# A change to a kernel

A Trainium2 kernel in raw Bass. Each change is traced through the code before it is run; then its result is given, and at the end why.

## The inputs

The reference program's inputs, by name, type and shape:

~~~text
x: float32 [16, 128, 512]
ctx_1024: float32 [16, 128, 256]
fside_BxSx2_0: float32 [16, 128, 2]
L0_xattn_Wq: float32 [512, 512]
L0_xattn_Wkv: float32 [256, 1024]
L0_xattn_Wout: float32 [512, 512]
L0_xattn_bout: float32 [512]
L0_ffn_gate_w: float32 [16, 512]
L0_ffn_bias: float32 [16]
L0_ffn_shared_w1: float32 [352, 512]
L0_ffn_shared_w3: float32 [352, 512]
L0_ffn_shared_w2: float32 [512, 352]
L0_ffn_w1: float32 [16, 352, 512]
L0_ffn_w3: float32 [16, 352, 512]
L0_ffn_w2: float32 [16, 512, 352]
~~~

## The kernel

This version passes the check below. Parts that the changes do not touch are left out, as marked.

~~~python
from contextlib import ExitStack
from math import pi
import concourse.bass as bass
from concourse import mybir
F32 = mybir.dt.float32
F16 = mybir.dt.float16
U32 = mybir.dt.uint32
I32 = mybir.dt.int32
ACT = mybir.ActivationFunctionType
ALU = mybir.AluOpType
AX_X = mybir.AxisListType.X
P = 128
B = 16
DIM, CTX_DIM = 512, 256
KC, KCC = DIM // P, CTX_DIM // P
HEADS, HD = 32, 16
PAIRS = HEADS // 2
STACK = 4 * HD
VW = HD + 1
CH = 4
NCH = HEADS // CH
HALF = HEADS // 2
RING = 4
PLACED = 8
SUB = 2
COUNTED, TABLED = 3, 10
ROT = HD // 2
E, TOPK = 16, 2
INNER = 352
W13 = 2 * INNER
ICH = [(0, P), (P, P), (2 * P, INNER - 2 * P)]
T = B * P
GROUPS = B * TOPK
LEAST = (T * TOPK) // (SUB * P)
TILES = LEAST + E - 1
SUBS = SUB * TILES
SHARED = B // SUB
EPS = 1e-5
SCALE = HD ** -0.5
W_SCALE = 2.0 ** 8
ROUND = float(3 << 22)
class TileSems:
    def __init__(self, sem):
        self.xe_loaded = [sem(f"xe_loaded{n}") for n in range(2)]
        self.xe_gathered = [sem(f"xe_gathered{n}") for n in range(2)]
        self.xeT_done = sem("xeT_done")
# ... lines 47 to 54 left out
        self.y_done = sem("y_done")
        self.y_ready = sem("y_ready")
def build(nc, x, ctxT, pos, wq, wkv, wo, bout, gateT, gbias, s13, s2, e13, e2, out):
    with ExitStack() as stack:
        def sb(name, shape, dt=F32):
            return stack.enter_context(nc.sbuf_tensor(name, shape, dt))
        def ps(name, shape, dt=F32):
            return stack.enter_context(nc.psum_tensor(name, shape, dt))
        def sem(name):
            return stack.enter_context(nc.semaphore(name))
        xn2_dram = nc.dram_tensor("xn2_dram", [T, 2 * DIM], F16, kind="Internal").ap()
        stream = sb("stream", [P, B, DIM])
# ... lines 67 to 78 left out
        before = sb("before", [P, P], F16)
# ... lines 80 to 150 left out
        w13 = sb("w13", [P, 2, KC, W13])
        w2 = sb("w2", [P, 2, len(ICH), DIM])
# ... lines 153 to 159 left out
        def split_in(words):
            at = words.bitcast(F16)
            return (at[:, 0:2 * KC * W13].rearrange("p (a c n) -> p a c n", a=2, c=KC),
                    at[:, 2 * KC * W13:].rearrange("p (a c n) -> p a c n", a=2, c=len(ICH)))
        split = {0: split_in(used_twice[:, 0:each]), 1: split_in(used_twice[:, each:2 * each]),
                 "shared": split_in(used_twice_too[:, 0:each])}
        xe = sb("xe", [P, 2, 2, DIM], F16)
# ... lines 167 to 207 left out
        xn2_stored = sem("xn2_stored"); gate_done = sem("gate_done"); logits_kept = sem("logits_kept")
# ... lines 209 to 212 left out
        w13_loaded = [sem(f"w13_loaded{n}") for n in range(2)]
        w2_loaded = [sem(f"w2_loaded{n}") for n in range(2)]
# ... lines 215 to 217 left out
        sems = TileSems(sem)
        out_stored = sem("out_stored"); y_added = sem("y_added")
        x_t = x.rearrange("b p d -> p b d")
        block = stack.enter_context(nc.Block())
        def later(b, n):
            return not isinstance(b, int) or b >= n
        def pipeline(body, eng, first, last, loop_from, loops, ahead=()):
            def step(b, par):
                def on(d, part, *args):
                    if isinstance(b, int) and b + d == 0 and part in ahead:
                        return
                    if not isinstance(b, int) or 0 <= b + d < B:
                        part(b + d, (par + d) % 2, *args)
                body(b, on)
# ... lines 232 to 238 left out
        def tile_count(eng):
            eng.wait_ge(experts_known, 3)
            return eng.value_load(tiles_in_use[0:1, 0:1], min_val=LEAST, max_val=TILES)
        def pairs(body, eng, ahead=None, halves=False):
            kinds = ["shared"] * SHARED + ["routed"] * TILES + [None] * 2
            parts = [(u,) for u in range(SUB)] if halves else [()]
            def one(*args):
                for part in parts:
                    if ahead:
                        ahead(*args, *part)
                    body(*args, *part)
            def two(r, base):
                for u in range(2):
                    one(r * 2 + (base + u), u, ["routed"] * 3)
            def one_if_used(j, *args):
                for part in parts:
                    if ahead and args[-1][2]:
                        with eng.If(count > j + (1 - SHARED)):
                            ahead(j, *args, *part)
                    body(j, *args, *part)
            def some_if_used(pairs_of):
                first, rest = pairs_of[0], pairs_of[1:]
                with eng.If(count > first[0] - SHARED):
                    one_if_used(*first)
                    if rest:
                        some_if_used(rest)
            for j in range(SHARED + 2):
                one(j, j % 2, kinds[j:j + 3])
            with eng.Fori(0, (LEAST - 4) // 2) as r:
                two(r, SHARED + 2)
            count = tile_count(eng)
            done = SHARED + LEAST - 2
            with eng.Fori(0, (TILES - 1 - LEAST) // 2) as r:
                some_if_used([(r * 2 + (done + u), u, ["routed"] * 3) for u in range(2)])
            some_if_used([(j, j % 2, kinds[j:j + 3]) for j in range(SHARED + TILES - 3, SHARED + TILES)])
            return count
        def split_no(j):
            return j - (SHARED - 2)
        assert SHARED % 2 == 0 and LEAST % 2 == 0 and TILES % 2 == 1
        @block.sync
        def _(sp):
            sp.nop().then_inc(xn2_stored, 16)
            sp.dma_start(stream[:, 0:1, :], x_t[:, 0:1, :]).then_inc(x_early, 16)
            sp.dma_start(wkv_in, wkv.rearrange("(c p) n -> p c n", p=P)).then_inc(w_kv, 16)
# ... lines 283 to 292 left out
            def store_xn2(b, par):
                sp.wait_ge(xn2_lo, b + 1)
                sp.wait_ge(xn2_stored, b * 16 + 16)
                sp.dma_start(xn2_dram[bass.ds(b * P, P)], xn2_parts[:, par].rearrange("p a d -> p (a d)")).then_inc(xn2_stored, 16)
            def load_ctx(b, half):
                if later(b, 2):
                    sp.wait_ge(ctx_lo, b - 1)
                sp.wait_ge(ctx_loaded, b * 16)
                sp.dma_start(ctx_sb[:, half], ctxT[bass.ds(b, 1)].rearrange("o (c p) t -> p (o c) t", p=P)).then_inc(ctx_loaded, 16)
            def step(b, on):
                on(4, load_ctx)
                if isinstance(b, int) and b == B:
                    sp.wait_ge(xn2_stored, 3 * 16)
                    for n in range(2):
                        sp.dma_start(xe[:, n].rearrange("p a d -> p (a d)"), xn2_dram[n * P:(n + 1) * P]).then_inc(sems.xe_loaded[n], 16)
                on(-1, store_xn2)
            load_ctx(2, 0)
            load_ctx(3, 1)
            sp.wait_ge(w_lo, KCC + 2 * KC)
            sp.dma_start(w13[:, 0], s13.rearrange("(c p) n -> p c n", p=P)).then_inc(w_shared, 16)
            sp.dma_start(w2[:, 0, 0:2, :], s2[0:2 * P].rearrange("(c p) n -> p c n", p=P)).then_inc(w_shared, 16)
            sp.dma_start(w2[0:ICH[2][1], 0, 2, :], s2[2 * P:INNER]).then_inc(w_shared, 16)
            pipeline(step, sp, 0, B, 2, (B - 6) // 2)
            sp.wait_ge(xn2_stored, B * 16 + 16)
            def expert_of(j, kept):
                e = sp.value_load(tile_expert_i[0:1, bass.ds(j - SHARED, 1)], min_val=0, max_val=E - 1)
                new = {"cond": sp.value_load(tile_new[0:1, bass.ds(j - SHARED, 1)], min_val=0, max_val=1)} if kept else {}
                return e, new
            def load_weights(j, par):
                e, new = expert_of(j, True)
                done = split_no(j - 2)
                sp.wait_ge(lo13, done * KC)
                sp.dma_start(w13[:, par], e13[bass.ds(e, 1)].rearrange("o (c p) n -> p (o c) n", p=P), **new).then_inc(w13_loaded[par], 16)
                sp.wait_ge(lo2, done * len(ICH))
                sp.dma_start(w2[:, par, 0:2, :], e2[bass.ds(e, 1), 0:2 * P].rearrange("o (c p) n -> p (o c) n", p=P), **new).then_inc(w2_loaded[par], 16)
                sp.dma_start(w2[0:ICH[2][1], par, 2, :], e2[bass.ds(e, 1), 2 * P:INNER].rearrange("o p n -> (o p) n"), **new).then_inc(w2_loaded[par], 16)
            FIRST = SHARED // 2
            def first_weights(n):
                for par in range(2):
                    piece = n - (FIRST + par) * SUB
                    if piece not in range(3):
                        continue
                    if piece == 0:
                        sp.wait_ge(experts_known, 3)
                    e, _ = expert_of(SHARED + par, False)
                    if piece < 2:
                        sp.wait_ge(lo13, KC)
                        c = piece * KC // 2
                        sp.dma_start(w13[:, par, c:c + KC // 2], e13[bass.ds(e, 1), c * P:(c + KC // 2) * P].rearrange("o (c p) n -> p (o c) n", p=P)).then_inc(w13_loaded[par], 16)
                    else:
                        sp.wait_ge(lo2, len(ICH))
                        sp.dma_start(w2[:, par, 0:2, :], e2[bass.ds(e, 1), 0:2 * P].rearrange("o (c p) n -> p (o c) n", p=P)).then_inc(w2_loaded[par], 16)
                        sp.dma_start(w2[0:ICH[2][1], par, 2, :], e2[bass.ds(e, 1), 2 * P:INNER].rearrange("o p n -> (o p) n")).then_inc(w2_loaded[par], 16)
            def load_rows(n, u):
                sp.wait_ge(sems.xeT_done, n - 1)
                sp.dma_start(xe[:, u].rearrange("p a d -> p (a d)"), xn2_dram[n * P:(n + 1) * P]).then_inc(sems.xe_loaded[u], 16)
            def ahead(j, par, kinds):
                if kinds[0] == "routed" and kinds[2]:
                    load_weights(j + 2, par)
            def pair(j, par, kinds):
                if kinds[0] == "shared":
                    for u in range(SUB):
                        n = j * SUB + u
                        if kinds[1] == "shared":
                            load_rows(n + 2, u)
                        first_weights(n)
                        sp.wait_ge(sems.y_ready, n + 1)
                        sp.dma_start(out[n * P:(n + 1) * P], stream[:, n, :]).then_inc(out_stored, 16)
            sp.dma_start(out[T:T + P], stream[:, 0, :]).then_inc(out_stored, 16)
            pairs(pair, sp, ahead=ahead)
            sp.wait_ge(out_stored, (B + 1) * 16)
        @block.tensor
        def _(pe):
            def transpose_rows(rows, done):
                for c in range(KC):
                    mm = pe.transpose(p_tr[:, c, :], rows[:, c * P:(c + 1) * P], ident[:])
                mm.then_inc(done, 1)
            def xn_transpose(b, par):
                pe.wait_ge(ln1_step, b * 4 + 4)
                if later(b, 1):
                    pe.wait_ge(xnT_lo, b)
                if later(b, 3):
                    pe.wait_ge(logits_kept, b - 2)
                transpose_rows(xn, xnT_done)
            PARTS = [(0, 0), (0, 1), (1, 0)]
            def product(to, rows, w, c, last):
                for r_part, w_part in PARTS:
                    mm = pe.matmul(to, rows[:, r_part, c, :], w[:, w_part, c, :],
                                   start=(c == 0 and r_part + w_part == 0), stop=(c == last and r_part == 1))
                return mm
            def project_q(b, par, c):
                if c == 0:
                    pe.wait_ge(xnT_lo, b + 1)
                    if later(b, 1):
                        pe.wait_ge(q_ready, b)
                    else:
                        pe.wait_ge(w_lo, KCC + KC)
                mm = product(p_qk[:, 0:DIM], xnT, wq16, c, KC - 1)
                if c == KC - 1:
                    mm.then_inc(q_done, 1)
            def project_k(b, par, c):
                if c == 0:
                    pe.wait_ge(ctx_lo, b + 1)
                    if later(b, 1):
                        pe.wait_ge(k_ready, b)
                    else:
                        pe.wait_ge(w_lo, KCC)
                mm = product(p_qk[:, DIM:2 * DIM], ctx16[:, par], wkv16[:, :, :, 0:DIM], c, KCC - 1)
                if c == KCC - 1:
                    mm.then_inc(k_done, 1)
            def project_v(b, par, c):
                if c == 0:
                    pe.wait_ge(ctx_lo, b + 1)
                    if later(b, 2):
                        pe.wait_ge(ln2_step, b * 5 - 9)
                    elif later(b, 1):
                        pe.wait_ge(vlo_ready, b)
                mm = product(p_v[:], ctx16[:, par], wkv16[:, :, :, DIM:2 * DIM], c, KCC - 1)
                if c == KCC - 1:
                    mm.then_inc(v_done, 1)
            def stack_transpose(b, par, g):
# ... lines 414 to 419 left out
                elif g == 2:
                    pe.wait_ge(kT_ready[0], b * 2 + 2)
                else:
                    pe.wait_ge(qT_ready, b * 2 + 2)
                for n in range(8):
# ... lines 425 to 443 left out
            def negmax_transpose(b, par):
                pe.wait_ge(max_ready, b * NCH + NCH)
                pe.wait_ge(kT_ready[1], b * 2 + 2)
                pe.transpose(p_st[:, 0, :], negmax[:], ident16[:]).then_inc(negT_done, 1)
            def shifted_scores(b, par, c):
                if c == 0:
                    pe.wait_ge(negT_ready, b + 1)
                if c >= 2:
                    pe.wait_ge(phi_ready, b * NCH + c - 1)
                for n in range(CH):
                    h = CH * c + n
                    to = p_sc[c % 2][:, n * P:(n + 1) * P]
                    pe.matmul(to, kT[:, h // 2, h % 2, :], qT[:, h // 2, :], start=True, stop=False)
                    mm = pe.matmul(to, ident16[:, h:h + 1].broadcast_to([P, P]), negmaxT[:], start=False, stop=True)
                mm.then_inc(shifted, 1)
# ... lines 459 to 474 left out
            def attn_transpose(b, par):
                pe.wait_ge(attn_ready, b * 2 + 2)
                last_xn = B if isinstance(b, int) and b + 3 > B else b + 3
                pe.wait_ge(xnT_lo, last_xn)
                if isinstance(b, int) and b + 3 > B:
                    pe.wait_ge(logits_kept, b)
                transpose_rows(attn, attnT_done)
# ... lines 482 to 493 left out
            def xn2_transpose(b, par):
                pe.wait_ge(ln2_step, b * 5 + 5)
                pe.wait_ge(attnT_lo, b + 1)
                transpose_rows(xn2[:, par], xn2T_done)
            def gate_logits(b, par):
                pe.wait_ge(xn2T_ready, b + 1)
                for c in range(KC):
                    mm = pe.matmul(p_tr[:, 0, 0:E], xn2T[:, c, :], gate_sb[:, c, :], start=(c == 0), stop=(c == KC - 1))
                mm.then_inc(gate_done, 1)
# ... lines 503 to 554 left out
            def rows_transpose(n, u, j, kind):
                if kind == "shared":
                    pe.wait_ge(sems.xe_loaded[u], j * 16 + 16)
                else:
                    pe.wait_ge(sems.xe_gathered[u], (j - (SHARED - 1)) * 16)
                for a in range(2):
                    for c in range(KC):
                        mm = pe.transpose(p_xT[:, a, c, :], xe[:, u, a, c * P:(c + 1) * P], ident16[:])
                mm.then_inc(sems.xeT_done, 1)
            def gate_up(n, u, j, par, kind):
                pe.wait_ge(sems.xeT_ready, n + 1)
                if kind == "routed":
                    pe.wait_ge(lo13, split_no(j) * KC)
                w = split["shared" if kind == "shared" else par][0]
                for p_out, at, done in ((p_g, 0, sems.g_done), (p_u, INNER, sems.u_done)):
                    for c in range(KC):
                        for x_part, w_part in PARTS:
                            mm = pe.matmul(p_out, xeT[:, u, x_part, c, :], w[:, w_part, c, at:at + INNER],
                                           start=(c == 0 and x_part + w_part == 0), stop=(c == KC - 1 and x_part == 1))
                    mm.then_inc(done, 1)
            def hidden_transpose(n):
                pe.wait_ge(sems.hidden_ready, n + 1)
                for c in range(len(ICH)):
                    mm = pe.transpose(p_hT[:, c * P:(c + 1) * P], hidden[:, c * P:(c + 1) * P], ident[:])
                mm.then_inc(sems.hT_done, 1)
            def down(n, u, j, par, kind):
# ... lines 581 to 584 left out
                if kind == "routed":
                    pe.wait_ge(lo2, split_no(j) * len(ICH))
                w = split["shared" if kind == "shared" else par][1]
                for c, (i, k) in enumerate(ICH):
# ... lines 589 to 592 left out
            def count():
                pe.wait_ge(masks_ready, 1)
                pe.matmul(p_st32[:], before[:], mask16[:].rearrange("p g e -> p (g e)"), start=True, stop=False)
                for g in range(GROUPS - 1):
                    rest = GROUPS - 1 - g
                    pe.matmul(p_rank[:, g + 1:GROUPS, :], ones16[:],
                              mask16[:, g:g + 1, :].broadcast_to([P, rest, E]),
                              start=False, stop=(g == GROUPS - 2))
                for g in range(GROUPS):
                    mm = pe.matmul(p_total, ones16[:], mask16[:, g, :], start=(g == 0), stop=(g == GROUPS - 1))
                mm.then_inc(counted, 1)
            def place():
                pe.wait_ge(placed, GROUPS // PLACED + 1)
                for g in range(GROUPS):
                    pe.matmul(p_table, row_is[:, g, :], number_at[:, g].rearrange("p k t -> p (k t)"), start=(g == 0), stop=False)
                    mm = pe.matmul(p_table[:, SUBS:2 * SUBS], row_is[:, g, :], gate_lo_at[:, g, :], start=False, stop=(g == GROUPS - 1))
                mm.then_inc(table_made, 1)
            def pair(j, par, kinds):
                for u in range(SUB):
                    n = j * SUB + u
                    hidden_transpose(n)
                    if u == 0:
                        gate_up(n + 1, 1, j, par, kinds[0])
                    elif kinds[1]:
                        gate_up(n + 1, 0, j + 1, 1 - par, kinds[1])
                    if kinds[1]:
                        rows_transpose(n + 2, u, j + 1, kinds[1])
                    down(n, u, j, par, kinds[0])
                    if kinds[0] == "shared":
                        if n == COUNTED:
                            count()
                        if n == TABLED:
                            place()
# ... lines 626 to 630 left out
            rows_transpose(1, 1, 0, "shared")
            pe.wait_ge(lo13, KC)
            pe.wait_ge(lo2, len(ICH))
            gate_up(0, 0, 0, 0, "shared")
            pairs(pair, pe)
        @block.scalar
        def _(act):
            def xnT_copy(b, par):
                act.wait_ge(xnT_done, b + 1)
                if later(b, 1):
                    act.wait_ge(q_done, b)
                act.copy(xnT[:, 0], p_tr[:]).then_inc(xnT_hi, 1)
            def q_copy(b, par):
                act.wait_ge(q_done, b + 1)
                if later(b, 1):
                    act.wait_ge(rot_step, b * 2 - 1)
                    act.wait_ge(swapped, b * 2)
                act.activation(qk[:, 0:DIM], p_qk[:, 0:DIM], ACT.Copy, scale=1 / W_SCALE).then_inc(q_ready, 1)
            def k_copy(b, par):
                act.wait_ge(k_done, b + 1)
                if later(b, 1):
                    act.wait_ge(rot_step, b * 2 - 1)
                    act.wait_ge(swapped, b * 2)
                act.activation(qk[:, DIM:2 * DIM], p_qk[:, DIM:2 * DIM], ACT.Copy, scale=1 / W_SCALE).then_inc(k_ready, 1)
            def vhi_copy(b, par):
                act.wait_ge(v_done, b + 1)
                if later(b, 2):
                    act.wait_ge(pv_done, b * NCH - NCH)
                act.activation(vhi[:, par, :, 0:HD], p_v[:].rearrange("p (h d) -> p h d", d=HD), ACT.Copy, scale=1 / W_SCALE).then_inc(vhi_ready, 1)
            def hi_copy(b, par):
                act.wait_ge(rot_step, b * 2 + 2)
                if later(b, 1):
                    act.wait_ge(st_done, b * 4)
                act.copy(parts[:, :, 0:HD], rot[:].rearrange("p (h d) -> p h d", d=HD)).then_inc(hi_ready, 1)
            def qT_copy(b, par, half):
                act.wait_ge(st_done, b * 4 + (2 * half + 1))
                if later(b, 1):
                    act.wait_ge(shifted, b * NCH)
                act.copy(qT[:, 8 * half:8 * half + 8, :], p_st[:]).then_inc(qT_ready, 1)
            def kT_copy(b, par):
                act.wait_ge(st_done, b * 4 + 4)
                for a in range(2):
                    rows = slice(a * STACK, (a + 1) * STACK)
                    act.copy(kT[rows, 8:16, a, :], p_st[rows]).then_inc(kT_ready[1], 1)
            def exp(b, par, c):
                act.wait_ge(shifted, b * NCH + c + 1)
                if later(b, 1) or c >= RING:
                    act.wait_ge(plo_ready, b * NCH + c + 1 - RING)
                act.activation(prob[:, c % RING, :], p_sc[c % 2][:], ACT.Exp, scale=SCALE).then_inc(exp_ready, 1)
                if later(b, 1) or c >= RING:
                    act.wait_ge(pv_done, b * NCH + c + 1 - RING)
                act.activation(phi[:, c % RING, :], p_sc[c % 2][:], ACT.Exp, scale=SCALE).then_inc(phi_ready, 1)
            def attnT_copy(b, par):
                act.wait_ge(attnT_done, b + 1)
                if later(b, 1):
                    act.wait_ge(wo_done, b)
                act.copy(attnT[:, 0], p_tr[:]).then_inc(attnT_hi, 1)
            def xn2T_copy(b, par):
                act.wait_ge(xn2T_done, b + 1)
                act.copy(xn2T[:], p_tr[:]).then_inc(xn2T_ready, 1)
            def xn2_high(b, par):
                act.wait_ge(ln2_step, b * 5 + 5)
                if later(b, 1):
                    act.wait_ge(xn2_stored, b * 16)
                act.copy(xn2_parts[:, par, 0], xn2[:, par]).then_inc(xn2_hi, 1)
            def ctx_high(b, par):
                act.wait_ge(ctx_loaded, b * 16 + 16)
                if later(b, 2):
                    act.wait_ge(k_done, b - 1)
                    act.wait_ge(v_done, b - 1)
                act.copy(ctx16[:, par, 0], ctx_sb[:, par]).then_inc(ctx_hi, 1)
            def weights_high(to, rows, chunks, loaded):
                act.wait_ge(loaded, 16)
                for c in range(chunks):
                    act.activation(to[:, 0, c], rows[:, c], ACT.Copy, scale=W_SCALE).then_inc(w_hi, 1)
            def split_shared():
                act.wait_ge(w_shared, 3 * 16)
                act.wait_ge(shifted, B * NCH)
                for c in range(KC):
                    act.activation(split["shared"][0][:, 0, c], w13[:, 0, c], ACT.Copy, scale=W_SCALE).then_inc(hi13, 1)
                for c, (i, k) in enumerate(ICH):
                    act.activation(split["shared"][1][0:k, 0, c], w2[0:k, 0, c], ACT.Copy, scale=W_SCALE).then_inc(hi2, 1)
            def keep_logits(b, par):
                act.wait_ge(gate_done, b + 1)
                act.copy(logits[:, bass.ds(b, 1), :], p_tr[:, 0:1, 0:E]).then_inc(logits_kept, 1)
            weights_high(wkv16, wkv_in, KCC, w_kv)
            ctx_high(0, 0)
# ... lines 718 to 744 left out
                on(1, exp, 0)
                if isinstance(b, int) and b == B - 1:
                    split_shared()
                if isinstance(b, int) and b == -2:
                    weights_high(wo16, wo_in, KC, w_o)
            pipeline(step, act, -3, B, 2, (B - 5) // 2, ahead=[ctx_high, xnT_copy])
            act.wait_ge(logits_kept, B)
            act.activation(score[:], logits[:], ACT.Exp, scale=-1.0).then_inc(gate_exp, 1)
            def xeT_copy(n, u):
                act.wait_ge(sems.xeT_done, n + 1)
                if later(n, 2):
                    act.wait_ge(sems.u_done, n - 1)
                act.copy(xeT[:, u], p_xT).then_inc(sems.xeT_ready, 1)
            def gate_act(n):
                act.wait_ge(sems.g_done, n + 1)
                if later(n, 1):
                    act.wait_ge(sems.hidden_ready, n)
                act.activation(act_g[:], p_g, ACT.Silu, scale=1 / W_SCALE).then_inc(sems.act_ready, 1)
            def hT_high(n):
                act.wait_ge(sems.hT_done, n + 1)
                if later(n, 1):
                    act.wait_ge(sems.y_done, n)
                act.copy(hiddenT[:, 0], p_hT.rearrange("p (c t) -> p c t", t=P)).then_inc(sems.hT_hi, 1)
            def w13_high(j, par, c):
                if c == 0:
                    if isinstance(j, int) and j == SHARED:
                        act.wait_ge(table_made, 1)
                    act.wait_ge(w13_loaded[par], (j - SHARED - par) * 8 + 32)
                    act.wait_ge(sems.u_done, (j - 1) * SUB)
                act.activation(split[par][0][:, 0, c], w13[:, par, c], ACT.Copy, scale=W_SCALE).then_inc(hi13, 1)
            def w2_high(j, par, c):
                if c == 0:
                    act.wait_ge(w2_loaded[par], (j - SHARED - par) * 16 + 32)
                    act.wait_ge(sems.y_done, (j - 1) * SUB)
                k = ICH[c][1]
                act.activation(split[par][1][0:k, 0, c], w2[0:k, par, c], ACT.Copy, scale=W_SCALE).then_inc(hi2, 1)
            xeT_copy(0, 0)
            xeT_copy(1, 1)
            gate_act(0)
            def pair(j, par, kinds):
                n = j * SUB
                split_next = kinds[1] == "routed"
                hT_high(n)
                if split_next:
                    w13_high(j + 1, 1 - par, 0)
                    w13_high(j + 1, 1 - par, 1)
                gate_act(n + 1)
                if split_next:
                    w13_high(j + 1, 1 - par, 2)
                    w13_high(j + 1, 1 - par, 3)
                if kinds[1]:
                    xeT_copy(n + 2, 0)
                hT_high(n + 1)
                if split_next:
                    w2_high(j + 1, 1 - par, 0)
                    w2_high(j + 1, 1 - par, 1)
                if kinds[1]:
                    gate_act(n + 2)
                if split_next:
                    w2_high(j + 1, 1 - par, 2)
                if kinds[1]:
                    xeT_copy(n + 3, 1)
            pairs(pair, act)
        @block.vector
        def _(dve):
            def ln(step, per, at, b, rows, stats, mv, rstd_ready, rstd, to, part):
                base = b * per + at
                if part == "stats":
                    dve.bn_stats(stats[:], rows).then_inc(step, 1)
                    dve.wait_ge(step, base + 1)
                    dve.memset(carrier_dve[:], 0.0)
                    dve.bn_aggr(mv[:], stats[:]).then_inc(step, 1)
                    dve.wait_ge(step, base + 2)
                    dve.tensor_scalar(mv[:, 1:2], mv[:, 1:2], EPS, None, ALU.add).then_inc(step, 1)
                else:
                    dve.wait_ge(rstd_ready, b + 1)
                    dve.tensor_scalar(to, rows, mv[:, 0:1], rstd[:, 0:1], ALU.subtract, ALU.mult).then_inc(step, 1)
            def row(b):
                return stream[:, bass.ds(b, 1), :].rearrange("p o d -> p (o d)")
            def ln1_stats(b, par):
                if not later(b, 2):
                    dve.wait_ge(x_early, b * 16 + 16)
                else:
                    dve.wait_ge(x_late, 16)
                ln(ln1_step, 4, 0, b, row(b), stats1, mv1, rstd1_ready, rstd1, xn[:], "stats")
            def ln1_norm(b, par):
                if later(b, 1):
                    dve.wait_ge(xnT_done, b)
                ln(ln1_step, 4, 0, b, row(b), stats1, mv1, rstd1_ready, rstd1, xn[:], "norm")
            def ln2_stats(b, par):
                dve.wait_ge(ln2_step, b * 5 + 1)
                dve.memset(carrier_dve[:], 0.0)
                ln(ln2_step, 5, 1, b, row(b), stats2, mv2, rstd2_ready, rstd2, xn2[:, par, :], "stats")
            def ln2_norm(b, par):
                if later(b, 2):
                    dve.wait_ge(xn2_lo, b - 1)
                    dve.wait_ge(xn2T_done, b - 1)
                ln(ln2_step, 5, 1, b, row(b), stats2, mv2, rstd2_ready, rstd2, xn2[:, par, :], "norm")
            def xnT_low(b, par):
                dve.wait_ge(xnT_hi, b + 1)
                dve.tensor_tensor(xnT[:, 1], p_tr[:], xnT[:, 0], ALU.subtract).then_inc(xnT_lo, 1)
            def attnT_low(b, par):
                dve.wait_ge(attnT_hi, b + 1)
                dve.tensor_tensor(attnT[:, 1], p_tr[:], attnT[:, 0], ALU.subtract).then_inc(attnT_lo, 1)
            def weights_low(to, rows, chunks, before_them):
                for c in range(chunks):
                    dve.wait_ge(w_hi, before_them + c + 1)
                    dve.scalar_tensor_tensor(to[:, 1, c], rows[:, c], W_SCALE, to[:, 0, c], ALU.mult, ALU.subtract).then_inc(w_lo, 1)
            def residual(b, par):
                dve.wait_ge(wo_done, b + 1)
                dve.wait_ge(bias_added, b + 1)
                dve.scalar_tensor_tensor(row(b), p_v[:], 1 / W_SCALE, row(b), ALU.mult, ALU.add).then_inc(ln2_step, 1)
            def vlo_make(b, par):
                dve.wait_ge(vhi_ready, b + 1)
                dve.scalar_tensor_tensor(vlo[:, par, :, 0:HD], p_v[:].rearrange("p (h d) -> p h d", d=HD), 1 / W_SCALE,
                                         vhi[:, par, :, 0:HD], ALU.mult, ALU.subtract).then_inc(vlo_ready, 1)
            def rotate_cos(b, par):
                dve.wait_ge(q_ready, b + 1)
                dve.wait_ge(k_ready, b + 1)
                if later(b, 1):
                    dve.wait_ge(lo_ready, b)
                c = cos_t[:, bass.ds(b, 1), :].broadcast_to([P, 2 * HEADS, HD])
                dve.tensor_tensor(rot[:].rearrange("p (h d) -> p h d", d=HD), qk[:].rearrange("p (h d) -> p h d", d=HD), c, ALU.mult).then_inc(rot_step, 1)
            def rotate_add(b, par):
                dve.wait_ge(rot_step, b * 2 + 1)
                dve.wait_ge(swapped, b * 2 + 2)
                dve.tensor_tensor(rot[:], rot[:], swp[:], ALU.add).then_inc(rot_step, 1)
            def parts_double(b, par):
                dve.wait_ge(lo_ready, b + 1)
                q, k = parts[:, 0:HEADS], parts[:, HEADS:2 * HEADS]
                dve.tensor_copy(q[:, :, 2 * HD:4 * HD], q[:, :, 0:2 * HD]).then_inc(parts_ready, 1)
                dve.tensor_copy(k[:, :, 2 * HD:3 * HD], k[:, :, HD:2 * HD]).then_inc(parts_ready, 1)
                dve.tensor_copy(k[:, :, 3 * HD:4 * HD], k[:, :, 0:HD]).then_inc(parts_ready, 1)
            def kT_copy(b, par):
                dve.wait_ge(st_done, b * 4 + 2)
                for a in range(2):
                    rows = slice(a * STACK, (a + 1) * STACK)
                    dve.tensor_copy(kT[rows, 0:8, a, :], p_st[rows]).then_inc(kT_ready[0], 1)
            def row_max(b, par, c):
                dve.wait_ge(scored, b * NCH + c + 1)
                if c == 0 and later(b, 1):
                    dve.wait_ge(negT_done, b)
                dve.tensor_reduce(negmax[:, CH * c:CH * c + CH], p_sc[c % 2][:].rearrange("p (h t) -> p h t", t=P),
                                  AX_X, ALU.max, negate=True).then_inc(max_ready, 1)
            def neg_copy(b, par):
                dve.wait_ge(negT_done, b + 1)
                if later(b, 1):
                    dve.wait_ge(shifted, b * NCH)
                dve.tensor_copy(negmaxT[:], p_st[:, 0, :]).then_inc(negT_ready, 1)
# ... lines 894 to 904 left out
            def w2_low(to, par, c):
                k = ICH[c][1]
                dve.scalar_tensor_tensor(to[1][0:k, 1, c], w2[0:k, par, c], W_SCALE, to[1][0:k, 0, c],
                                         ALU.mult, ALU.subtract).then_inc(lo2, 1)
            def w13_low(to, par, c):
                dve.scalar_tensor_tensor(to[0][:, 1, c], w13[:, par, c], W_SCALE, to[0][:, 0, c],
                                         ALU.mult, ALU.subtract).then_inc(lo13, 1)
            def split_shared():
                dve.wait_ge(w_shared, 3 * 16)
                for c in range(KC):
                    dve.wait_ge(hi13, c + 1)
                    w13_low(split["shared"], 0, c)
                for c in range(len(ICH)):
                    dve.wait_ge(hi2, c + 1)
                    w2_low(split["shared"], 0, c)
            dve.wait_ge(x_early, 16)
            ln1_stats(0, 0)
# ... lines 922 to 968 left out
                on(0, neg_copy)
                on(-1, attnT_low)
                if isinstance(b, int) and b == B - 0:
                    split_shared()
                on(1, rotate_cos)
                on(1, rotate_add)
                on(2, ln1_norm)
                on(-1, residual)
                on(3, ln1_stats)
                on(-1, ln2_stats)
                on(1, parts_double)
                on(-1, ln2_norm)
                if isinstance(b, int) and b == -2:
                    weights_low(wo16, wo_in, KC, KCC + KC)
            pipeline(step, dve, -3, B, 3, (B - 6) // 2, ahead=[ln1_stats, ln1_norm, xnT_low])
            def hidden_make(n):
                dve.wait_ge(sems.act_ready, n + 1)
                dve.wait_ge(sems.u_done, n + 1)
                if later(n, 1):
                    dve.wait_ge(sems.hT_done, n)
                dve.tensor_tensor(hidden[:, 0:INNER], p_u, act_g[:], ALU.mult).then_inc(sems.hidden_ready, 1)
            def hT_low(n):
                dve.wait_ge(sems.hT_hi, n + 1)
                dve.tensor_tensor(hiddenT[:, 1], p_hT.rearrange("p (c t) -> p c t", t=P), hiddenT[:, 0], ALU.subtract).then_inc(sems.hT_lo, 1)
            def y_take(n, u, j, par, kind):
                dve.wait_ge(sems.y_done, n + 1)
                if kind == "shared":
                    dve.scalar_tensor_tensor(row(n), p_y[u][:], W_SCALE ** -2, row(n), ALU.mult, ALU.add).then_inc(sems.y_ready, 1)
                else:
                    q = n - B
                    if later(j, SHARED + 2):
                        dve.wait_ge(y_added, (j - (SHARED + 1)) * (SUB * 16))
                    dve.tensor_scalar(ye[:, par, u], p_y[u][:], gate_at[:, bass.ds(q, 1)], None, ALU.mult).then_inc(sems.y_ready, 1)
            hidden_make(0)
            steps = [0]
            def then(ins):
                ins.then_inc(route, 1)
                steps[0] += 1
                dve.wait_ge(route, steps[0])
            def each_e(row_of_e, n):
                return row_of_e.rearrange("p (o e) -> p o e", o=1).broadcast_to([P, n, E])
            def each_sub(t):
                return t[:].rearrange("p (g o) -> p g o", o=1).broadcast_to([P, GROUPS, SUBS])
            def two_best(batches_of):
                for b in batches_of:
                    then(dve.max(best[:, b, :], routing[:, b, :]))
                    then(dve.max_index(best_at[:, b, :], best[:, b, :], routing[:, b, :]))
            def routing_scores():
                dve.wait_ge(gate_exp, 1)
                then(dve.tensor_scalar(score[:], score[:], 1.0, None, ALU.add))
                then(dve.reciprocal(score[:], score[:]))
                then(dve.tensor_tensor(routing[:], score[:], each_e(gbias_sb[:], B), ALU.add))
            def choose():
                then(dve.tensor_copy(chosen[:], best_at[:, :, 0:TOPK]))
                chosen_g = chosen[:].rearrange("p b (k o) -> p (b k) o", o=1)
                then(dve.tensor_tensor(mask[:], each_e(expert_no[:], GROUPS), chosen_g.broadcast_to([P, GROUPS, E]), ALU.is_equal))
                dve.tensor_copy(mask16[:], mask[:]).then_inc(masks_ready, 1)
            def pick():
                s4 = score[:].rearrange("p b (o e) -> p b o e", o=1).broadcast_to([P, B, TOPK, E])
                w4 = work[:].rearrange("p (b k) e -> p b k e", k=TOPK)
                m4 = mask[:].rearrange("p (b k) e -> p b k e", k=TOPK)
                then(dve.tensor_tensor(w4, m4, s4, ALU.mult))
                then(dve.tensor_reduce(picked[:], w4, AX_X, ALU.add))
                then(dve.tensor_reduce(pick_sum[:], picked[:], AX_X, ALU.add))
            def gates_make():
                then(dve.reciprocal(pick_sum[:], pick_sum[:]))
                then(dve.tensor_tensor(gates[:], picked[:], pick_sum[:].rearrange("p (b o) -> p b o", o=1).broadcast_to([P, B, TOPK]),
                                       ALU.mult))
                g = gates[:].rearrange("p b k -> p (b k)")
                then(dve.tensor_scalar(gate_hi[:], g, W_SCALE, None, ALU.mult))
                then(dve.scalar_tensor_tensor(gate_lo[:], g, W_SCALE, gate_hi[:], ALU.mult, ALU.subtract))
            def tiles_make():
                dve.wait_ge(counted, 1)
                rows = SUB * P
                then(dve.tensor_scalar(tiles_of[:], p_total, 1 / rows, (rows - 1) / rows - 0.5 + 0.5 / rows, ALU.mult, ALU.add))
                then(dve.tensor_scalar(tiles_of[:], tiles_of[:], ROUND, -ROUND, ALU.add, ALU.add))
# ... lines 1045 to 1049 left out
                then(dve.tensor_scalar(tile_expert[:], tile_expert[:], float(E - 1), None, ALU.min))
                dve.tensor_copy(tile_expert_i[:], tile_expert[:]).then_inc(experts_known, 1)
                dve.tensor_tensor(tile_new[:, 2:TILES], tile_expert[:, 2:TILES], tile_expert[:, 0:TILES - 2],
                                  ALU.not_equal).then_inc(experts_known, 1)
                dve.tensor_copy(tiles_in_use[:], tiles_end[:, E - 1:E]).then_inc(experts_known, 1)
            def slots_make():
                then(dve.scalar_tensor_tensor(work[:], each_e(first_slot[:], GROUPS), float(SUB * P), p_rank, ALU.mult, ALU.add))
                then(dve.tensor_tensor(work[:], work[:], mask[:], ALU.mult))
                then(dve.tensor_reduce(slot[:], work[:], AX_X, ALU.add))
            def slot_parts():
                then(dve.tensor_scalar(slot_tile[:], slot[:], 1 / P, -0.5 + 0.5 / P, ALU.mult, ALU.add))
                then(dve.tensor_scalar(slot_tile[:], slot_tile[:], ROUND, -ROUND, ALU.add, ALU.add))
                then(dve.scalar_tensor_tensor(slot_row[:], slot_tile[:], float(-P), slot[:], ALU.mult, ALU.add))
            def rows_of(g):
                dve.tensor_tensor(row_is[:, g:g + PLACED], slot_row[:, g:g + PLACED].rearrange("p (g o) -> p g o", o=1).broadcast_to([P, PLACED, P]),
                                  row_no[:].rearrange("p (o t) -> p o t", o=1).broadcast_to([P, PLACED, P]), ALU.is_equal).then_inc(placed, 1)
            def subs_of():
                then(dve.tensor_tensor(in_sub[:], each_sub(slot_tile), tile_no[:].rearrange("p (o t) -> p o t", o=1).broadcast_to([P, GROUPS, SUBS]),
                                       ALU.is_equal))
            def numbers_of():
                then(dve.tensor_tensor(number_at[:, :, 0, :], in_sub[:], each_sub(token_no), ALU.mult))
            def gates_of(part):
                to, of = ((number_at[:, :, 1, :], gate_hi), (gate_lo_at, gate_lo))[part]
                then(dve.tensor_tensor(to, in_sub[:], each_sub(of), ALU.mult))
                if part == 1:
                    dve.nop().then_inc(placed, 1)
            def tables():
                dve.wait_ge(table_made, 1)
                then(dve.tensor_scalar(gate_at[:], p_table[:, SUBS:2 * SUBS], W_SCALE ** -3, None, ALU.mult))
                then(dve.scalar_tensor_tensor(token_at[:], p_table[:, 0:SUBS], 0.0, spare_no[:], ALU.is_equal, ALU.mult))
                then(dve.scalar_tensor_tensor(token_at[:], p_table[:, 0:SUBS], float(T), token_at[:], ALU.add, ALU.add))
                dve.tensor_copy(to_rows[:], token_at[:]).then_inc(table_ready, 1)
                dve.tensor_scalar(from_rows[:], token_at[:], float(T - 1), None, ALU.min).then_inc(table_ready, 1)
# ... lines 1083 to 1094 left out
            def beside(n, part):
                for do, *args in routing_work.get((n, part), ()):
                    do(*args)
            def w13_next(j, par, chunks):
                for c in chunks:
                    dve.wait_ge(hi13, split_no(j) * KC - (KC - 1 - c))
                    w13_low(split[par], par, c)
            def w2_next(j, par, chunks):
                for c in chunks:
                    dve.wait_ge(hi2, split_no(j) * len(ICH) - (len(ICH) - 1 - c))
                    w2_low(split[par], par, c)
            def pair(j, par, kinds):
                for u, split_next, before_hidden, after_hidden in ((0, w13_next, (0, 1), (2, 3)), (1, w2_next, (0, 1), (2,))):
                    n = j * SUB + u
                    hT_low(n)
                    if kinds[1] == "routed":
                        split_next(j + 1, 1 - par, before_hidden)
                    if kinds[0] == "shared":
                        beside(n, 0)
                    if u == 0 or kinds[1]:
                        hidden_make(n + 1)
                    if kinds[1] == "routed":
                        split_next(j + 1, 1 - par, after_hidden)
                    if kinds[0] == "shared":
                        beside(n, 1)
                    y_take(n, u, j, par, kinds[0])
            pairs(pair, dve)
        @block.gpsimd
        def _(pool):
            def rstd(step, need, to, mv, ready):
                pool.wait_ge(step, need)
                pool.tensor_tensor(to[:], mv[:, 1:2], minus_half[:], ALU.pow).then_inc(ready, 1)
            def rstd1_make(b, par):
                rstd(ln1_step, b * 4 + 3, rstd1, mv1, rstd1_ready)
            def rstd2_make(b, par):
                rstd(ln2_step, b * 5 + 4, rstd2, mv2, rstd2_ready)
            def ctx_low(b, par):
                pool.wait_ge(ctx_hi, b + 1)
                pool.tensor_tensor(ctx16[:, par, 1], ctx_sb[:, par], ctx16[:, par, 0], ALU.subtract).then_inc(ctx_lo, 1)
# ... lines 1134 to 1148 left out
            pool.memset(one_e[:], 1.0).then_inc(cleared, 1)
            pool.iota(row_no[:], [[1, P]], base=0, channel_multiplier=0, allow_small_or_imprecise_dtypes=True).then_inc(cleared, 1)
            pool.iota(token_no[:], [[P, B], [0, TOPK]], base=-T, channel_multiplier=1, allow_small_or_imprecise_dtypes=True).then_inc(cleared, 1)
            pool.iota(expert_no[:], [[1, E]], base=0, channel_multiplier=0, allow_small_or_imprecise_dtypes=True).then_inc(cleared, 1)
            pool.iota(tile_no[:], [[1, SUBS]], base=0, channel_multiplier=0, allow_small_or_imprecise_dtypes=True).then_inc(cleared, 1)
            pool.iota(spare_no[:], [[0, SUBS]], base=0, channel_multiplier=1, allow_small_or_imprecise_dtypes=True).then_inc(cleared, 1)
            pool.wait_ge(cleared, 13)
            pool.affine_select(out=before[:], in_=before[:], compare_op=ALU.is_gt, fill=0.0, base=0,
# ... lines 1157 to 1159 left out
            def row(b):
                return stream[:, bass.ds(b, 1), :].rearrange("p o d -> p (o d)")
            def bias_add(b, par):
                pool.wait_ge(ln1_step, b * 4 + 4)
                pool.tensor_tensor(row(b), row(b), bout_sb[:], ALU.add).then_inc(bias_added, 1)
# ... lines 1165 to 1175 left out
            def lo_make(b, par):
                pool.wait_ge(hi_ready, b + 1)
                pool.tensor_tensor(parts[:, :, HD:2 * HD], rot[:].rearrange("p (h d) -> p h d", d=HD), parts[:, :, 0:HD],
                                   ALU.subtract).then_inc(lo_ready, 1)
            def plo_make(b, par, c):
                pool.wait_ge(phi_ready, b * NCH + c + 1)
                if later(b, 1) or c >= RING:
                    pool.wait_ge(pv_done, b * NCH + c + 1 - RING)
                pool.tensor_tensor(plo[:, c % RING, :], prob[:, c % RING, :], phi[:, c % RING, :], ALU.subtract).then_inc(plo_ready, 1)
            pool.wait_ge(tables_ready, 1)
            def xn2_low(b, par):
                pool.wait_ge(xn2_hi, b + 1)
                pool.tensor_tensor(xn2_parts[:, par, 1], xn2[:, par], xn2_parts[:, par, 0], ALU.subtract).then_inc(xn2_lo, 1)
# ... lines 1189 to 1206 left out
            def gather(j, par, u):
                q = (j - SHARED) * SUB + u
                pool.tensor_copy(from_at[:, par, u:u + 1], from_rows[:, bass.ds(q, 1)]).then_inc(from_copied, 1)
                pool.wait_ge(from_copied, q + 1)
                pool.wait_ge(sems.xeT_done, j * SUB + (u - 1))
                pool.tensor_tensor(carrier_pool[:, u:u + 1], minus_half[:], minus_half[:], ALU.mult)
                pool.indirect_dma_start(out=xe[:, u].rearrange("p a d -> p (a d)"), out_offset=None, in_=xn2_dram,
                                        in_offset=bass.IndirectOffsetOnAxis(ap=from_at[:, par, u:u + 1], axis=0)).then_inc(sems.xe_gathered[u], 16)
            def ahead(j, par, kinds, u):
                if kinds[0] == "routed" and kinds[2]:
                    gather(j + 2, par, u)
            def add_rows(j, par, u):
                q = (j - SHARED) * SUB + u
                pool.tensor_copy(to_at[:, par, u:u + 1], to_rows[:, bass.ds(q, 1)]).then_inc(to_copied, 1)
                pool.wait_ge(to_copied, q + 1)
                pool.wait_ge(sems.y_ready, j * SUB + (u + 1))
                if u or later(j, SHARED + 1):
                    pool.wait_ge(y_added, q * 16)
                pool.tensor_tensor(carrier_pool[:, SUB + u:SUB + u + 1], minus_half[:], minus_half[:], ALU.mult)
                pool.indirect_dma_start(out=out, out_offset=bass.IndirectOffsetOnAxis(ap=to_at[:, par, u:u + 1], axis=0),
                                        in_=ye[:, par, u], in_offset=None, compute_op=ALU.add).then_inc(y_added, 16)
            def pair(j, par, kinds, u):
                if kinds[0] == "shared":
                    if j == SHARED - 2:
                        if u == 0:
                            pool.wait_ge(table_ready, 2)
                            pool.wait_ge(xn2_stored, B * 16 + 16)
                        gather(SHARED, 0, u)
                    if j == SHARED - 1:
                        gather(SHARED + 1, 1, u)
                        if u:
                            pool.wait_ge(out_stored, (B + 1) * 16)
                else:
                    add_rows(j, par, u)
            used = pairs(pair, pool, ahead=ahead, halves=True)
            pool.wait_ge(y_added, used * (SUB * 16))
            pool.tensor_tensor(carrier_pool[:, 2 * SUB:2 * SUB + 1], minus_half[:], minus_half[:], ALU.mult)
def kernel(**inputs):
# ... lines 1245 to 1247 left out
    def turned(a):
        return np.ascontiguousarray(np.swapaxes(np.asarray(a), -1, -2))
# ... lines 1250 to 1263 left out
    args = {k: nc.dram_tensor(k, v.shape, mybir.dt.from_np(v.dtype), kind="ExternalInput").ap() for k, v in arrays.items()}
    out = nc.dram_tensor("out", (T + P, DIM), F32, kind="ExternalOutput").ap()
# ... lines 1266 to 1269 left out
~~~

## The check

Each version is built for the chip and then run in the instruction-level simulator with its race detector on. The run must end, and the outputs must be finite and agree with the reference within bounds. A version can fail by a data race, a semaphore race, a deadlock, NaN or inf, wrong values, a read of memory that it has not written, or a refusal by the build. The simulator fills memory that was never written with NaN and refuses most reads of bytes that still belong to an earlier tile. The race detector takes semaphore waits and drains, with what follows from them, as order. Queue order serves between TensorE's matmuls and transposes, except in the row-tile case below; on another engine it does not order a compute instruction's write after an earlier compute instruction's read, whatever the distance. It also counts as data races, when nothing orders them, two engines on one PSUM bank and 32-partition quadrant, reads included; two matmuls from different row tiles of one tiling mode into one bank and quadrant; and two Pool instructions in which different Q7 cores both read or both write the same 16 partitions, the cores being counted from each operand's start partition. A wait on an engine's compute instruction covers its earlier compute instructions. Most reads of SBUF or PSUM bytes last written under another tensor's name are refused, padding included.

## Change 1, to the kernel above

~~~diff
--- before.py
+++ after.py
@@ -318,44 +318,25 @@
                 e = sp.value_load(tile_expert_i[0:1, bass.ds(j - SHARED, 1)], min_val=0, max_val=E - 1)
                 new = {"cond": sp.value_load(tile_new[0:1, bass.ds(j - SHARED, 1)], min_val=0, max_val=1)} if kept else {}
                 return e, new
-            def load_weights(j, par):
-                e, new = expert_of(j, True)
-                done = split_no(j - 2)
+            def load_weights(j, par, kept):
+                e, new = expert_of(j, kept)
+                done = split_no(j - 2) if kept else 1
                 sp.wait_ge(lo13, done * KC)
                 sp.dma_start(w13[:, par], e13[bass.ds(e, 1)].rearrange("o (c p) n -> p (o c) n", p=P), **new).then_inc(w13_loaded[par], 16)
                 sp.wait_ge(lo2, done * len(ICH))
                 sp.dma_start(w2[:, par, 0:2, :], e2[bass.ds(e, 1), 0:2 * P].rearrange("o (c p) n -> p (o c) n", p=P), **new).then_inc(w2_loaded[par], 16)
                 sp.dma_start(w2[0:ICH[2][1], par, 2, :], e2[bass.ds(e, 1), 2 * P:INNER].rearrange("o p n -> (o p) n"), **new).then_inc(w2_loaded[par], 16)
             FIRST = SHARED // 2
-            def first_weights(n):
-                for par in range(2):
-                    piece = n - (FIRST + par) * SUB
-                    if piece not in range(3):
-                        continue
-                    if piece == 0:
-                        sp.wait_ge(experts_known, 3)
-                    e, _ = expert_of(SHARED + par, False)
-                    if piece < 2:
-                        sp.wait_ge(lo13, KC)
-                        c = piece * KC // 2
-                        sp.dma_start(w13[:, par, c:c + KC // 2], e13[bass.ds(e, 1), c * P:(c + KC // 2) * P].rearrange("o (c p) n -> p (o c) n", p=P)).then_inc(w13_loaded[par], 16)
-                    else:
-                        sp.wait_ge(lo2, len(ICH))
-                        sp.dma_start(w2[:, par, 0:2, :], e2[bass.ds(e, 1), 0:2 * P].rearrange("o (c p) n -> p (o c) n", p=P)).then_inc(w2_loaded[par], 16)
-                        sp.dma_start(w2[0:ICH[2][1], par, 2, :], e2[bass.ds(e, 1), 2 * P:INNER].rearrange("o p n -> (o p) n")).then_inc(w2_loaded[par], 16)
-            def load_rows(n, u):
-                sp.wait_ge(sems.xeT_done, n - 1)
-                sp.dma_start(xe[:, u].rearrange("p a d -> p (a d)"), xn2_dram[n * P:(n + 1) * P]).then_inc(sems.xe_loaded[u], 16)
             def ahead(j, par, kinds):
                 if kinds[0] == "routed" and kinds[2]:
-                    load_weights(j + 2, par)
+                    load_weights(j + 2, par, True)
             def pair(j, par, kinds):
                 if kinds[0] == "shared":
+                    if j in (FIRST, FIRST + 1):
+                        sp.wait_ge(experts_known, 3)
+                        load_weights(j - FIRST + SHARED, par, False)
                     for u in range(SUB):
                         n = j * SUB + u
-                        if kinds[1] == "shared":
-                            load_rows(n + 2, u)
-                        first_weights(n)
                         sp.wait_ge(sems.y_ready, n + 1)
                         sp.dma_start(out[n * P:(n + 1) * P], stream[:, n, :]).then_inc(out_stored, 16)
             sp.dma_start(out[T:T + P], stream[:, 0, :]).then_inc(out_stored, 16)
@@ -769,7 +750,7 @@
                 if c == 0:
                     if isinstance(j, int) and j == SHARED:
                         act.wait_ge(table_made, 1)
-                    act.wait_ge(w13_loaded[par], (j - SHARED - par) * 8 + 32)
+                    act.wait_ge(w13_loaded[par], (j - SHARED - par) * 8 + 16)
                     act.wait_ge(sems.u_done, (j - 1) * SUB)
                 act.activation(split[par][0][:, 0, c], w13[:, par, c], ACT.Copy, scale=W_SCALE).then_inc(hi13, 1)
             def w2_high(j, par, c):
@@ -778,8 +759,14 @@
                     act.wait_ge(sems.y_done, (j - 1) * SUB)
                 k = ICH[c][1]
                 act.activation(split[par][1][0:k, 0, c], w2[0:k, par, c], ACT.Copy, scale=W_SCALE).then_inc(hi2, 1)
+            def load_rows(n, u):
+                act.wait_ge(sems.xeT_done, n - 1)
+                act.dma_start(xe[:, u].rearrange("p a d -> p (a d)"), xn2_dram[n * P:(n + 1) * P]).then_inc(sems.xe_loaded[u], 16)
+            act.wait_ge(xn2_stored, B * 16 + 16)
             xeT_copy(0, 0)
+            load_rows(2, 0)
             xeT_copy(1, 1)
+            load_rows(3, 1)
             gate_act(0)
             def pair(j, par, kinds):
                 n = j * SUB
@@ -794,6 +781,8 @@
                     w13_high(j + 1, 1 - par, 3)
                 if kinds[1]:
                     xeT_copy(n + 2, 0)
+                    if kinds[2] == "shared":
+                        load_rows(n + 4, 0)
                 hT_high(n + 1)
                 if split_next:
                     w2_high(j + 1, 1 - par, 0)
@@ -804,6 +793,8 @@
                     w2_high(j + 1, 1 - par, 2)
                 if kinds[1]:
                     xeT_copy(n + 3, 1)
+                    if kinds[2] == "shared":
+                        load_rows(n + 5, 1)
             pairs(pair, act)
         @block.vector
         def _(dve):
~~~

### Trace

1. Hunks in order.
   - SP `load_weights` gains `kept`. With `kept` false, `done` is 1 and the copies are unconditional. It touches `w13`, `w2`, `w13_loaded`, `w2_loaded`, `lo13` and `lo2`.
   - SP `first_weights` is removed. It had two w13 pieces and one w2 step per parity.
   - SP `load_rows` is removed, along with its calls in `pair`. It touched `xe`, `xn2_dram`, `xe_loaded` and `xeT_done`.
   - SP `pair` calls `load_weights` at j = 4 and 5, after `experts_known`.
   - ACT `w13_high` changes its constant from 32 to 16.
   - ACT gains `load_rows`, a wait on `xn2_stored`, two loads before `gate_act(0)`, and two per `pair` while `kinds[2] == "shared"`.

2. First weights, counts. SHARED = 8 and FIRST = 4. At j = 4 the call is `load_weights(8, 0, False)`, and at j = 5 it is `load_weights(9, 1, False)`. Each raises `w13_loaded[par]` once by 16 and `w2_loaded[par]` twice by 16. The waits in `w13_high` become (8-8-0)*8+16 = 16 for j = 8, 16 for j = 9 with par 1, 32 for j = 10, and 48 for j = 12. Every later `load_weights(..., True)` adds 16 per parity, so the counts match the copies. `w2_high` waits for 32, 32, 64 against two copies of 16 each, unchanged.

3. First weights, buffers. Can the copy into `w13[:, 0]` overtake readers of the shared weights? `sp.wait_ge(lo13, done * KC)` is 4, reached when DVE has made all four low parts, and each of those followed `hi13`, so ACT has read too. For `w2[:, 0]` the wait is `lo2` >= 3. Half 1 has no earlier reader under the names `w13` and `w2` among the printed lines. The expert number is read after `sp.wait_ge(experts_known, 3)`. The whole-half w13 operand has the same form as the `kept` copy. These lines close the buffer question.

4. Could SP now stall others? At j = 4 it waits on `experts_known` before storing tile 8. The old code waited at n = 8 also. Row loads no longer sit behind that wait. `tiles_make` needs `counted`, raised by PE at n = 3, and none of that depends on SP stores. `w13_high(8, 0, 0)` runs in ACT's pair 7, and the copies it needs leave SP after `y_ready` >= 8, which DVE reaches in pair 3. No cycle.

5. ACT row loads, coverage. The prelude loads tiles 2 and 3. Pairs 0 to 5 have `kinds[2] == "shared"` and load n+4 and n+5: 4 and 5 at j = 0, 8 and 9 at j = 2, 14 and 15 at j = 5. SP still loads 0 and 1 in its step at b = B. PE waits `xe_loaded[u]` >= j*16+16, i.e. 16, 32, ..., 128, and eight copies per u arrive. In the loops `kinds[2]` is "routed", so no register-valued n reaches the slice.

6. ACT row loads, order. `load_rows(2, 0)` waits `xeT_done` >= 1, so PE has read tile 0 out of `xe[:, 0]`. `load_rows(3, 1)` waits for 2. At j = 5, tile 14 waits for 13, the transpose of tile 12. Each increment of `xe_loaded[u]` after SP's first one follows PE's wait on the former value through `xeT_done`, so two issuing engines never have increments of it in flight together. `gather(8, 0, 0)` waits `xeT_done` >= 15, after tile 14 was loaded and read. The DRAM source is covered by `act.wait_ge(xn2_stored, B * 16 + 16)`: 272, reached only by all 16 chained stores and the nop. A DMA from ACT into SBUF is legal.

7. Could the ACT queue deadlock on this? PE's `rows_transpose(2, 0, 1)` in pair 0 needs the load that ACT issues after `xeT_copy(0, 0)`, which needs PE's first transpose, done before `pairs`. In pair j ACT reaches `load_rows(n + 4, 0)` after `xeT_copy(n + 2, 0)`, and PE needs it only in pair j+1. The wait for 272 needs `xn2_hi` 16 from ACT's own pipeline, already issued. No cycle.

8. The removed SP loads also carried order for their neighbours. Just before `pairs(pair, sp, ...)` stands `sp.dma_start(out[T:T + P], stream[:, 0, :]).then_inc(out_stored, 16)`, a read of row 0 of `stream`. Row 0 is later written by `y_take(0, ...)`: `dve.scalar_tensor_tensor(row(n), p_y[u][:], ..., row(n), ...)`. Question: what makes that write follow the DMA's read?

9. Before the change, SP issued `load_rows(2, 0)` right after that DMA, on the same queue. PE in pair 0 runs `rows_transpose(n + 2, u, ...)`, waiting `xe_loaded[0]` >= 32, and only then `down(0, ...)`. DVE's `dve.wait_ge(sems.y_done, n + 1)` follows `down`. The Trainium skill's DMA page states that within one queue of one SDMA engine, when a later descriptor completes, an earlier one is guaranteed to have finished reading. Both copies span 128 partitions, thus 16 engines each. So `xe_loaded[0]` at 32 implied that row 0 had been read.

10. After the change the 32 comes from a DMA on ACT's queue, a different ring. Its completion says nothing about SP's reads. The other waits before the write in DVE's pair 0 need checking. `hT_low(0)` waits `hT_hi` from ACT. `hidden_make(1)` waits `act_ready`, `u_done` and `hT_done`. The printed routing functions wait `gate_exp`, `counted` and `table_made`. None follows SP's DMA. `out_stored` is waited on only by Pool in pair 7 and by SP at the end. Lines 581 to 584 of `down` and lines 1083 to 1094 are not printed, but no printed SP semaphore raised after that DMA could serve there before `y_done` 1. SP's next actions are a wait on `y_ready` >= 1, raised by the very write in question, and later weight copies. `xn2_stored` 272 precedes the DMA's issue, so it gives no order either. SP's read and DVE's write of `stream[:, 0, :]` are unordered.

11. Other SP stores read `stream[:, n, :]` after `y_ready` n+1, and no later writer of those rows exists, since routed tiles write `ye`. Their order is intact. `out` itself is guarded for Pool by `out_stored` 17*16.

12. Weighing. Weight counts, row-load counts and slot reuse hold, and no cycle appears. The fault is the lost link between the spare-row store and `y_take(0)`. It lacks an ordering wait on every schedule, so the race detector should report it even where timing happens to be kind. The bytes land in the spare rows of `out`, so wrong values would be a weaker symptom. The forecast is a data race on `stream` row 0.

Verdict before the run: it fails with a data race (chance of passing: 8 in 100).

### Result

The version failed with a data race.

~~~text
RaceCondition: Single-core race (core 0)
WRITE(stream) without proper synchronization with prior op READ(stream) that updates out_stored to 16, but this WRITE only waited on out_stored >= 0. The prior op is SDMA packets on HWDGE queue of SP (qSPDynamicHW) engines 0,1,2,3,4,5,6,7,8,9,10,11,12,13,14,15 (#45 on engine 0).
Prior Instruction I-168 :  SP DMACopy wait:S[xn2_stored]>=272 out=[dt.float32@out_set+1048576:[[512, 128], [1, 512]]] in=[dt.float32@stream_set:[[8192, 128], [1, 512]]] queue=qSPDynamicHW mode=Copy oob_is_err=True cce_op=AluOpType.bypass single_packet=False ant_dge_precooked=True  update:S[out_stored]+=16
Current Instruction I-6963 : DVE TensorScalarPtr wait:S[y_done]>=1 out=[dt.float32@stream_set:[[8192, 128], [1, 512]]] in=[dt.float32@p_sc0_set:[[512, 128], [1, 512]], 0.0000152587890625, dt.float32@stream_set:[[8192, 128], [1, 512]]] op0=AluOpType.mult reverse0=False op1=AluOpType.add reverse1=False apply_transpose=False is_tensor_scalar_addr=False is_scalar_tensor_tensor=True is_tensor_tensor_scan=False negate_second_output=False  update:S[y_ready]++1
~~~

## Trying a fix

Steps 8 to 10 found it: I-168 is SP's spare-row store reading row 0 of `stream`, and I-6963 is `y_take(0, ...)`, which waits for `y_done` 1 but for `out_stored` only 0. DVE needs `out_stored` 16 there; the row loads can stay on ACT.

~~~diff
--- before.py
+++ after.py
@@ -985,4 +985,6 @@
                 dve.wait_ge(sems.y_done, n + 1)
                 if kind == "shared":
+                    if n == 0:
+                        dve.wait_ge(out_stored, 16)
                     dve.scalar_tensor_tensor(row(n), p_y[u][:], W_SCALE ** -2, row(n), ALU.mult, ALU.add).then_inc(sems.y_ready, 1)
                 else:
~~~

The full 16 means that the spare-row store has finished its read. The next `out_stored` increment comes from tile 0's store, issued after `y_ready` 1 and so after this wait, so the count is unambiguous. No cycle appears: the spare-row store needs only `xn2_stored` 272, which ACT also waits for. Rows 1 to 15 have no earlier SP read in the printed tail. The remaining risk is a hidden second fault in the moved loads. Chance of passing: 91 in 100.

The patched version passed the check.

The pass confirms that one wait on `out_stored` 16 before `y_take(0, ...)` removes the reported race and that no other fault shows under the check; the patched version was not run on a chip. The patch cures the fault. DVE may now wait at row 0, and the whole change stays.

## Why change 1 failed

The deciding rule is in the Trainium skill's DMA page: within one queue of one SDMA engine, a later descriptor's completion means that the earlier one has finished reading. Before the change, the row load for tile 2, queued behind the spare-row store, carried that to DVE through PE.

On a chip the read is equally unordered, so old and new values could mix (not run). They would reach only `out[T:T + P]`, the rows that `to_rows` uses for spare slots. Whether `kernel` returns those rows is not printed, so harm to the result is unclear.

The trace in hindsight. The forecast was right, and by the real cause. Steps 8 to 10 decided it: they asked what the removed SP loads had ordered and ruled out the printed waits before the write. Step 10 flagged the unprinted parts of `down` and of the DVE routing code. The result settles that doubt: no wait there ordered the write after the store's read. The patched version keeps the ACT row loads and the new weight counts, so the closures in steps 2 to 7 agree with its pass under the check.

To carry over. When DMAs move from one issuing queue to another, list the earlier DMAs on the old queue whose finished reads were implied by the moved DMAs' completion, and check that some chain of waits still puts each of those reads before its source is overwritten.
